# A change to a kernel

A Trainium2 kernel in raw Bass. Each change is traced through the code before it is run; then its result is given, and at the end why.

## The inputs

The reference program's inputs, by name, type and shape:

~~~text
x: float32 [64, 32, 512]
cond_128: float32 [64, 128]
fside_S_0: float32 [32]
L0_cond_W0: float32 [128, 128]
L0_cond_b0: float32 [128]
L0_cond_W1: float32 [128, 128]
L0_cond_b1: float32 [128]
L0_cond_W2: float32 [128, 8]
L0_cond_b2: float32 [8]
L0_cond_weight: float32 [8, 32, 32, 1]
L0_cond_bias_k: float32 [8, 32]
L0_attn_Wq: float32 [512, 512]
L0_attn_Wkv: float32 [512, 32]
L0_attn_Wo: float32 [512, 512]
L0_cond2_weight: float32 [32, 8, 9]
L0_cond2_c_weight: float32 [32, 128]
L0_ffn_W_org: float32 [512, 512]
L0_ffn_lora_down: float32 [8, 512, 64]
L0_ffn_lora_up: float32 [8, 64, 512]
L0_ffn_lora_keys: float32 [8, 128]
L0_ffn_Wq: float32 [128, 512]
~~~

## The kernel

This version passes the check below. Parts that the changes do not touch are left out, as marked.

~~~python
import concourse.bass as bass
from concourse import mybir
from contextlib import ExitStack
F32 = mybir.dt.float32
F32R = mybir.dt.float32r
ALU = mybir.AluOpType
ACT = mybir.ActivationFunctionType
AX = mybir.AxisListType
P = 128
BATCH, SEQ, DIM = 64, 32, 512
TOK = BATCH * SEQ
GROUPS = 8
GT = TOK // GROUPS
GB = GT // SEQ
NQ = GT // P
PH = DIM // P
HEADS, HD = 32, 16
HC = P // HD
PAIRS = GB // 2
EXPERTS, RANK = 8, 64
MIX = 8
HI, LO = 0, 1
# ... lines 23 to 32 left out
KEEP_AT, KEEP_N = columns(KEEP)
WEIGHTS = ["wq", "wo", "wd", "worg", "wu"]
def build(nc, x_d, start_d, keep_d, kvc_d, w_d, swap_d, out_d):
    ctx = ExitStack()
    with ctx:
        def sb(name, shape, dt=F32):
            return ctx.enter_context(nc.sbuf_tensor(name, shape, dt))
        def sem(name):
            return ctx.enter_context(nc.semaphore(name))
        W = {n: sb(n, [P, 2, PH, DIM], F32R) for n in WEIGHTS}
        wkv = sb("wkv", [P, 2, PH, 4, 2 * HD], F32R)
        wconv = sb("wconv", [P, 2, 3, P], F32R)
        keep = sb("keep", [P, KEEP_N])
        c1_y = sb("c1_y", [P, 2, PH, GT], F32R)
        o_h = sb("o_h", [P, 2, PH, GT], F32R)
        q_x = sb("q_x", [P, 2, PH * GT], F32R)
        kdiag = sb("kdiag", [P, 2, HC, GT], F32R)
# ... lines 50 to 55 stand in the diff
        soft = sb("soft", [P, 5, DIM])
        aggb = sb("aggb", [P, TOK])
        ctxb = sb("ctxb", [P, BATCH])
        mixd = sb("mixd", [P, 2, NQ, 4, SEQ], F32R)
        mix_att = sb("mix_att", [P, BATCH // 4, MIX])
        mix_a = sb("mix_a", [P, NQ, SEQ])
        mix_hl = sb("mix_hl", [P, 2, NQ, SEQ], F32R)
        smx = sb("smx", [P, PAIRS, 2 * HC])
        ssum = sb("ssum", [P, PAIRS, 2 * HC])
        srec = sb("srec", [P, PAIRS, 2 * HC])
        ysum = sb("ysum", [P, PH, GB])
        co = sb("co", [P, 4, GB * EXPERTS])
        comx = sb("comx", [P, 3, GB])
        coef = sb("coef", [P, 2, EXPERTS // 2, GB])
        attd = sb("attd", [P, BATCH // 4])
        mixs = sb("mixs", [P, 24])
        keep_bank = sb("keep_bank", [P, SEQ * MIX])
        hmlp = aggb[:, 0:2 * BATCH].rearrange("p (a b) -> p a b", a=2)
        diag_att = aggb[:, DIM:DIM + BATCH // 4 * MIX]
        start = soft[:, 3:5, :].rearrange("p a b -> p (a b)")
        def st(name):
            a, b = START_AT[name]
            return start[:, a:b]
# ... lines 79 to 81 left out
        def q_half(s, k):
            return q_x[:, s, :].rearrange("p (b c s) -> p b c s", b=GB, c=PH)[:, :, 2 * k:2 * k + 2, :]
# ... lines 84 to 87 left out
        def yt_view(q):
            return ytbank[q].rearrange("p (b t o) -> p b t o", b=4, t=PH)
        def y_part(s, q):
            return c1_y[:, s, :, q * P:(q + 1) * P].rearrange("p t (o b) -> p b t o", b=4)
        ones = kp("ones")
        kvt = tmp[:, 0, 0:GT]
        kv_hl = soft[:, 3, :].bitcast(F32R).rearrange("p (s n) -> p s n", s=2)
        vnat = tmp[:, 1, :]
        kv_in = tmp[:, 0, 0:128].rearrange("p (t n) -> p t n", t=PH)
        def pb(name, banks=1):
            return ctx.enter_context(nc.psum_tensor(name, [P, banks, DIM], F32))
        feat, score, aux = pb("feat", 2), pb("score", 2), pb("aux", 2)
        rows = [pb(f"rows{q}") for q in range(NQ)]
        feat, sc = [feat[:, k, :] for k in range(2)], [score[:, k, :] for k in range(2)]
        row = [r[:, 0, :] for r in rows]
        small = aux[:, 1, :]
        ybank = [aux[:, 0, :], feat[0]]
# ... lines 105 to 111 stand in the diff
        out_done = [sem(f"out_done{q}") for q in range(NQ)]
        zeroed = sem("zeroed")
        w_hi, w_lo, kvc_hi, kvc_lo = sem("w_hi"), sem("w_lo"), sem("kvc_hi"), sem("kvc_lo")
        mlp_mm, mlp_act, mixs_dve, mixs_exp, bank_kept = (sem("mlp_mm"), sem("mlp_act"), sem("mixs_dve"),
                                                          sem("mixs_exp"), sem("bank_kept"))
        ctx_mm, ctx_done = sem("ctx_mm"), sem("ctx_done")
        agg_outer, agg_mm, agg_done = sem("agg_outer"), sem("agg_mm"), sem("agg_done")
        mix_prod, mix_red, mix_split, mix_ready = (sem("mix_prod"), sem("mix_red"), sem("mix_split"),
                                                   sem("mix_ready"))
        x_hi, x_lo = sem("x_hi"), sem("x_lo")
        c1_mm, c1_t, c1_hi, c1_lo = sem("c1_mm"), sem("c1_t"), sem("c1_hi"), sem("c1_lo")
        kv_mm, kv_t, kv_hi, kv_lo, v_tr, v_ready = (sem("kv_mm"), sem("kv_t"), sem("kv_hi"), sem("kv_lo"),
                                                    sem("v_tr"), sem("v_ready"))
        q_mm, q_hi, q_lo = sem("q_mm"), sem("q_hi"), sem("q_lo")
        s_mm, s_bias, s_max, s_sub, s_exp, s_sum, s_rec, s_norm, s_tr, p_hi, p_lo = (
            sem("s_mm"), sem("s_bias"), sem("s_max"), sem("s_sub"), sem("s_exp"), sem("s_sum"),
            sem("s_rec"), sem("s_norm"), sem("s_tr"), sem("p_hi"), sem("p_lo"))
        av_mm, o_hi, o_lo = sem("av_mm"), sem("o_hi"), sem("o_lo")
        wo_mm, x1_add = sem("wo_mm"), sem("x1_add")
        xph_hi, xph_lo = sem("xph_hi"), sem("xph_lo")
        y_mm, y_t, yt_mm, y_sum, y_hi, y_lo = sem("y_mm"), sem("y_t"), sem("yt_mm"), sem("y_sum"), sem("y_hi"), sem("y_lo")
        co_mm, co_dve, co_exp = sem("co_mm"), sem("co_dve"), sem("co_exp")
        h_mm, h_t, h_hi, h_lo = sem("h_mm"), sem("h_t"), sem("h_hi"), sem("h_lo")
        out_mm, out_add = sem("out_mm"), sem("out_add")
        swap_out = [sem(f"swap_out{q}") for q in range(NQ)]
        swap_rows = [swap_d[q].rearrange("t i m j -> (i m) t j") for q in range(NQ)]
        swap_cols = [swap_d[q].rearrange("t i m j -> (t i) (m j)") for q in range(NQ)]
# ... lines 139 to 174 stand in the diff
            def load_x(g):
                sp.dma_start(xin[:].rearrange("p (q c) -> p q c", q=NQ),
# ... lines 177 to 189 stand in the diff
                    sp.dma_start(out_g[:, bass.ds(b, 1), q].squeeze(1), x1[:, q, :]).then_inc(out_done[q], 16)
                for q in range(NQ):
# ... lines 192 to 217 stand in the diff
        @block.tensor
        def _(pe):
            def split_mm(out, a_hi, a_lo, b_hi, b_lo, first, last):
                pe.matmul(out, a_hi, b_hi, start=first, stop=False)
                pe.matmul(out, a_hi, b_lo, start=False, stop=False)
                return pe.matmul(out, a_lo, b_hi, start=False, stop=last)
            pe.wait_ge(zeroed, 3)
            pe.wait_ge(start_in, 16)
            pe.matmul(small[:, 0:BATCH], st("w0"), st("condT"), start=True, stop=True).then_inc(mlp_mm, 1)
            pe.matmul(sc[0][:, 0:BATCH], st("cwT"), st("condT"), start=True, stop=True).then_inc(ctx_mm, 1)
            pe.wait_ge(mlp_act, 1)
            pe.matmul(small[:, 0:BATCH], st("w1"), hmlp[:, 0, :], start=True, stop=True).then_inc(mlp_mm, 1)
            pe.wait_ge(mlp_act, 2)
            pe.matmul(small[0:BATCH, 0:MIX], hmlp[:, 1, :], st("w2"), start=True, stop=True).then_inc(mlp_mm, 1)
            pe.wait_ge(mixs_dve, 7)
            pe.matmul(small[:, 0:NB4 * MIX], st("sel")[0:BATCH, :], diag_att[0:BATCH, :],
                      start=True, stop=True).then_inc(mlp_mm, 1)
            def agg_part(c):
                pe.wait_ge(agg_outer, c + 1)
                if c == 0:
                    pe.wait_ge(keep_in, 16)
                    pe.wait_ge(ctx_done, 1)
                if c >= 2:
                    pe.wait_ge(agg_done, c - 1)
                pe.matmul(sc[c % 2], ones, soft[:, c % 2, :], start=True, stop=True).then_inc(agg_mm, 1)
            def mix(g):
                pe.wait_ge(x_hi, g + 1)
                pe.wait_ge(x_lo, NQ * (g + 1))
                pe.wait_ge(mix_ready, g + 1)
                for k in range(2):
                    for t in range(2 * k, 2 * k + 2):
                        for q in range(NQ):
# ... lines 250 to 252 left out
                            mm = split_mm(feat[k][:, at:at + P], xs[HI], xs[LO], ms[HI], ms[LO], True, True)
                    mm.then_inc(c1_mm, 1)
            def kv_and_q(g):
                pe.wait_ge(kvc_hi, 1)
                pe.wait_ge(kvc_lo, 1)
                for t in range(PH):
# ... lines 259 to 262 left out
                    mm = split_mm(small[:, 0:GT], ws[HI], ws[LO], c1_y[:, HI, t, :], c1_y[:, LO, t, :],
                                  t == 0, t == PH - 1)
                mm.then_inc(kv_mm, 1)
                pe.wait_ge(w_hi, PH)
                pe.wait_ge(w_lo, PH)
                for c in range(PH):
                    for t in range(PH):
                        ws = [W["wq"][:, s, t, c * P:(c + 1) * P] for s in (HI, LO)]
                        at = (c % 2) * GT
                        mm = split_mm(feat[c // 2][:, at:at + GT], ws[HI], ws[LO],
                                      c1_y[:, HI, t, :], c1_y[:, LO, t, :], t == 0, t == PH - 1)
                    if c % 2:
                        mm.then_inc(q_mm, 1)
            def scores(g, p):
# ... lines 277 to 282 left out
                for b in (2 * p, 2 * p + 1):
# ... lines 284 to 286 left out
                    mm = split_mm(sc[p % 2][:, at:at + GT], qs[HI], qs[LO], ks[HI], ks[LO], True, True)
                mm.then_inc(s_mm, 1)
            def attend(b):
                pe.wait_ge(v_ready, b + 1)
                for q in range(NQ):
                    pe.wait_ge(p_hi, PAIRS * b + 2 * q + 2)
                    pe.wait_ge(p_lo, PAIRS * b + 2 * q + 2)
                    for m in range(4):
# ... lines 295 to 297 left out
                        mm = split_mm(avbank[q][:, m // 2, m % 2 * GT:(m % 2 + 1) * GT],
                                      vs[HI], vs[LO], ps[HI], ps[LO], True, True)
                    mm.then_inc(av_mm, 1)
            def out_proj(b):
                pe.wait_ge(w_hi, 2 * PH)
                pe.wait_ge(w_lo, 2 * PH)
                for q in range(NQ):
                    pe.wait_ge(o_hi, 2 * (NQ * b + q + 1))
                    pe.wait_ge(o_lo, 2 * (NQ * b + q + 1))
                    for c in range(PH):
                        os = [o_h[:, s, c, q * P:(q + 1) * P] for s in (HI, LO)]
                        mm = split_mm(row[q], os[HI], os[LO], W["wo"][:, HI, c, :], W["wo"][:, LO, c, :],
                                      c == 0, c == PH - 1)
                    mm.then_inc(wo_mm, 1)
            def conv(b, with_front):
                for q in range(NQ):
                    pe.wait_ge(xph_hi, NQ * b + q + 1)
                    pe.wait_ge(xph_lo, NQ * b + q + 1)
                    if q == 1 and with_front:
                        pe.wait_ge(q_hi, 2 * (b + 1) + 1)
                        pe.wait_ge(q_lo, 2 * (b + 1) + 1)
                    for k in range(3):
                        xs = [xphase[:, s, 4 * q:4 * q + 4, k:k + P] for s in (HI, LO)]
                        mm = split_mm(ybank[q], wconv[:, HI, k, :], wconv[:, LO, k, :], xs[HI], xs[LO],
                                      k == 0, k == 2)
                    mm.then_inc(y_mm, 1)
            def transpose_y(b, with_front):
                for q in range(NQ):
# ... lines 326 to 328 left out
                    for m in range(4):
                        mm = pe.transpose(ytbank[q][:, m * P:(m + 1) * P], tmp[:, q, m * P:(m + 1) * P], kp("ident"))
                    mm.then_inc(yt_mm, 1)
            def coef_query(b):
                pe.wait_ge(y_sum, NQ * (b + 1))
                for t in range(PH):
                    mm = pe.matmul(small[:, 0:GB], kp("wq2")[:, t * P:(t + 1) * P], ysum[:, t, :],
                                   start=(t == 0), stop=(t == PH - 1))
                mm.then_inc(co_mm, 1)
            def coef_scores(b):
                pe.wait_ge(co_dve, CO * b + 2)
                pe.matmul(small[:, 64:64 + GB * EXPERTS], ones, co[:, 1, :], start=True, stop=True)\
                  .then_inc(co_mm, 1)
            def lora_down(b, k):
                pe.wait_ge(w_hi, 3 * PH)
                pe.wait_ge(w_lo, 3 * PH)
                pe.wait_ge(y_hi, NQ * (b + 1))
                pe.wait_ge(y_lo, NQ * (b + 1))
                for e in (2 * k, 2 * k + 1):
                    for t in range(PH):
                        ws = [W["wd"][:, s, t, e * P:(e + 1) * P] for s in (HI, LO)]
                        at = (e % 2) * GT
# ... lines 351 to 360 stand in the diff
                             t == 0, False)
# ... lines 362 to 378 stand in the diff
                if p == 0:
                    pe.wait_ge(agg_done, 4)
                scores(0, p)
            with pe.Fori(1, GROUPS) as g:
                attend(g - 1)
                mix(g)
                out_proj(g - 1)
                kv_and_q(g)
                conv(g - 1, True)
                scores(g, 0)
# ... lines 389 to 424 stand in the diff
                copy(q_x[:, HI, :], xin[:]).then_inc(x_hi, 1)
            def aggb_copy(c):
                act.wait_ge(agg_mm, c + 1)
                copy(aggb[:, c * DIM:(c + 1) * DIM], sc[c % 2]).then_inc(agg_done, 1)
            def c1_split(g):
                for k in range(2):
# ... lines 431 to 442 stand in the diff
            def probs_split(g, p):
                act.wait_ge(s_tr, PAIRS * g + p + 1)
                copy(probsT[:, HI, 2 * p:2 * p + 2].rearrange("p a b c -> p (a b c)"),
                     soft[:, 3 + p % 2, :]).then_inc(p_hi, 1)
            def o_split(b):
                for q in range(NQ):
# ... lines 449 to 463 stand in the diff
                               scale=1.0 / (SEQ * 128.0 ** 0.5)).then_inc(co_exp, 1)
            def h_split(b):
                for k in range(2):
# ... lines 467 to 540 stand in the diff
                return pool.tensor_tensor(out, whole, hi.bitcast(F32), ALU.subtract)
            pool.memset(kdiag[:].bitcast(F32).rearrange("p a b c -> p (a b c)"), 0.0).then_inc(zeroed, 1)
            pool.memset(vdiag[:].bitcast(F32).rearrange("p s b z c d -> p (s b z c d)"), 0.0).then_inc(zeroed, 1)
            pool.memset(xphase[:, :, :, 0:P + 2:P + 1].bitcast(F32), 0.0).then_inc(zeroed, 1)
            def split_weight(n):
                pool.wait_ge(w_hi, n + 1)
                pool.wait_ge(w_lo, n)
                w = W[WEIGHTS[n // PH]]
                lo_of(w[:, LO, n % PH, :], stage(n), w[:, HI, n % PH, :]).then_inc(w_lo, 1)
            def x_split(g):
                pool.wait_ge(x_hi, g + 1)
                for q in range(NQ):
                    sl = slice(q * DIM, (q + 1) * DIM)
                    lo_of(q_x[:, LO, sl], xin[:, sl], q_x[:, HI, sl]).then_inc(x_lo, 1)
            def mix_product(g):
                for q in range(NQ):
                    last = pool.tensor_tensor(
# ... lines 558 to 561 left out
            def mix_diag(g):
                pool.wait_ge(mix_split, 2 * (g + 1))
                pool.tensor_tensor(
                    mixd[:].rearrange("p s q m o -> p (s q) m o"),
                    mix_hl[:].bitcast(F32).rearrange("p s q o -> p (s q) o").unsqueeze(2)
                    .to_broadcast((P, 2 * NQ, 4, SEQ)),
                    kp("lane").unsqueeze(1).unsqueeze(3).to_broadcast((P, 2 * NQ, 4, SEQ)),
                    ALU.mult).then_inc(mix_ready, 1)
            def c1_split(g):
                for k in range(2):
                    pool.wait_ge(c1_hi, 2 * g + k + 1)
                    sl = [c1_y[:, s, 2 * k:2 * k + 2, :].rearrange("p a b -> p (a b)") for s in (HI, LO)]
                    lo_of(sl[LO], tmp[:, k, :], sl[HI]).then_inc(c1_lo, 1)
            def v_spread(g):
                pool.wait_ge(zeroed, 3)
# ... lines 577 to 583 left out
            def heads(ap):
                return ap.rearrange("p (h k) -> p h k", k=SEQ)
            def s_subtract(g, p):
                pool.wait_ge(s_max, PAIRS * g + p + 1)
# ... lines 588 to 590 left out
            def s_normalize(g, p):
                pool.wait_ge(s_rec, PAIRS * g + p + 1)
                s = heads(soft[:, p % 3, :])
                pool.tensor_tensor(s, s, srec[:, p, :].unsqueeze(2).to_broadcast((P, 2 * HC, SEQ)),
                                   ALU.mult).then_inc(s_norm, 1)
            def xph_split(b):
                for q in range(NQ):
                    pool.wait_ge(xph_hi, NQ * b + q + 1)
                    lo_of(xphase[:, LO, 4 * q:4 * q + 4, 1:P + 1],
                          xin[:, q * DIM:(q + 1) * DIM].rearrange("p (b j) -> p b j", b=4),
                          xphase[:, HI, 4 * q:4 * q + 4, 1:P + 1]).then_inc(xph_lo, 1)
            def h_split(b):
                for k in range(2):
                    pool.wait_ge(h_hi, 2 * b + k + 1)
                    sl = [o_h[:, s, 2 * k:2 * k + 2, :].rearrange("p a b -> p (a b)") for s in (HI, LO)]
                    lo_of(sl[LO], tmp[:, k, :], sl[HI]).then_inc(h_lo, 1)
            pool.wait_ge(kvc_hi, 1)
            lo_of(wkv[:, LO], kv_in.unsqueeze(2).to_broadcast((P, PH, 4, 2 * HD)), wkv[:, HI])
# ... lines 609 to 630 stand in the diff
            s_normalize(0, 0)
            s_subtract(0, 2)
            s_normalize(0, 1)
# ... lines 634 to 649 stand in the diff
                s_subtract(g, 2)
                s_normalize(g, 1)
                s_subtract(g, 3)
                s_normalize(g, 2)
                h_split(g - 1)
                s_normalize(g, 3)
                if not last:
                    pool.wait_ge(s_tr, PAIRS * g + 2)
                    mix_product(g + 1).then_inc(mix_prod, 1)
                    x_split(g + 1)
                    mix_diag(g + 1)
            with pool.Fori(1, GROUPS - 1) as g:
                body(g, False)
            body(GROUPS - 1, True)
            b = GROUPS - 1
            xph_split(b)
            h_split(b)
        @block.vector
        def _(dve):
            add, sub, mult = ALU.add, ALU.subtract, ALU.mult
            def heads(ap):
                return ap.rearrange("p (h k) -> p h k", k=SEQ)
            def split_weight(n):
                dve.wait_ge(w_hi, n + 1)
                w = W[WEIGHTS[n // PH]]
                dve.tensor_tensor(w[:, LO, n % PH, :], stage(n), w[:, HI, n % PH, :].bitcast(F32), sub)\
                   .then_inc(w_lo, 1)
            dve.wait_ge(start_in, 16)
            dve.tensor_copy(keep_bank[:], st("bank_w")).then_inc(bank_kept, 1)
            dve.wait_ge(ctx_mm, 1)
            dve.tensor_scalar(ctxb[:], sc[0][:, 0:BATCH], st("fside"), None, add).then_inc(ctx_done, 1)
# ... lines 681 to 683 left out
            dve.wait_ge(mlp_mm, 3)
            dve.tensor_tensor(lg[:, 0:MIX], small[0:B, 0:MIX], st("b2")[0:B, :], add).then_inc(mixs_dve, 1)
            dve.wait_ge(mixs_dve, 1)
            dve.tensor_reduce(lg[:, 16:17], lg[:, 0:MIX], AX.X, ALU.max).then_inc(mixs_dve, 1)
            dve.wait_ge(mixs_dve, 2)
            dve.tensor_scalar(lg[:, 0:MIX], lg[:, 0:MIX], lg[:, 16:17], None, sub).then_inc(mixs_dve, 1)
            dve.wait_ge(mixs_exp, 1)
            dve.tensor_reduce(lg[:, 17:18], lg[:, 8:8 + MIX], AX.X, add).then_inc(mixs_dve, 1)
            dve.wait_ge(mixs_dve, 4)
            dve.reciprocal(lg[:, 18:19], lg[:, 17:18]).then_inc(mixs_dve, 1)
            dve.wait_ge(mixs_dve, 5)
            dve.tensor_scalar(lg[:, 0:MIX], lg[:, 8:8 + MIX], lg[:, 18:19], None, mult).then_inc(mixs_dve, 1)
            dve.wait_ge(mixs_dve, 6)
            dve.tensor_tensor(diag_att[0:B, :].rearrange("p (q k) -> p q k", k=MIX),
                              lg[:, 0:MIX].unsqueeze(1).to_broadcast((B, NB4, MIX)),
                              st("qmask")[0:B, :].unsqueeze(2).to_broadcast((B, NB4, MIX)), mult)\
               .then_inc(mixs_dve, 1)
            dve.wait_ge(mlp_mm, 4)
            dve.tensor_copy(mix_att[:], small[:, 0:NB4 * MIX].rearrange("p (q k) -> p q k", k=MIX))\
               .then_inc(mixs_dve, 1)
            dve.wait_ge(mixs_dve, 8)
# ... lines 705 to 716 left out
            for q in range(NQ):
                last = dve.tensor_tensor(
# ... lines 719 to 739 left out
            def kv(g):
                dve.wait_ge(kv_mm, g + 1)
                dve.tensor_scalar(kvt, small[:, 0:GT], kp("kvscale"), None, mult).then_inc(kv_t, 1)
                dve.wait_ge(kv_hi, g + 1)
                dve.tensor_tensor(kv_hl[:, LO, :], kvt, kv_hl[:, HI, :].bitcast(F32), sub).then_inc(kv_lo, 1)
                dve.wait_ge(kv_lo, g + 1)
                dve.transpose(vnat, kv_hl.bitcast(F32).rearrange("p s n -> p (s n)")).then_inc(v_tr, 1)
            def q_rest(g):
                for k in range(2):
                    dve.wait_ge(q_hi, 2 * g + k + 1)
                    dve.tensor_tensor(q_half(LO, k), feat[k].rearrange("p (c b s) -> p b c s", c=2, b=GB),
                                      q_half(HI, k).bitcast(F32), sub).then_inc(q_lo, 1)
            def s_biased(g, p, first):
                n = PAIRS * g + p
                dve.wait_ge(s_mm, n + 1)
                if p == 3:
                    dve.wait_ge(s_tr, n - 2)
                elif not first:
                    dve.wait_ge(s_tr, PAIRS * g)
# ... lines 759 to 762 left out
                dve.tensor_reduce(smx[:, p, :], heads(s), AX.X, ALU.max).then_inc(s_max, 1)
            def s_total(g, p):
                n = PAIRS * g + p
                dve.wait_ge(s_exp, n + 1)
                dve.tensor_reduce(ssum[:, p, :], heads(soft[:, p % 3, :]), AX.X, add).then_inc(s_sum, 1)
                dve.wait_ge(s_sum, n + 1)
                dve.reciprocal(srec[:, p, :], ssum[:, p, :]).then_inc(s_rec, 1)
            def s_transpose(g, p, first):
# ... lines 771 to 774 left out
                dve.transpose(soft[:, 3 + p % 2, :], soft[:, p % 3, :]).then_inc(s_tr, 1)
            def probs_rest(g, p):
                dve.wait_ge(p_hi, PAIRS * g + p + 1)
                sl = [probsT[:, s, 2 * p:2 * p + 2].rearrange("p a b c -> p (a b c)") for s in (HI, LO)]
                dve.tensor_tensor(sl[LO], soft[:, 3 + p % 2, :], sl[HI].bitcast(F32), sub).then_inc(p_lo, 1)
            def o_rest(b):
                for q in range(NQ):
                    dve.wait_ge(o_hi, 2 * (NQ * b + q + 1))
                    for half in range(2):
                        dve.tensor_tensor(o_part(LO, half, q), av_part(half, q),
                                          o_part(HI, half, q).bitcast(F32), sub).then_inc(o_lo, 1)
            def attn_residual(b):
                for q in range(NQ):
                    dve.wait_ge(x1_in[q], 16 * (b + 1))
                    dve.wait_ge(wo_mm, NQ * b + q + 1)
                    dve.tensor_tensor(x1[:, q, :], row[q], x1[:, q, :], add).then_inc(x1_add, 1)
            def y_context(b, with_front):
                for q in range(NQ):
                    dve.wait_ge(y_mm, NQ * b + q + 1)
                    if with_front:
                        dve.wait_ge(c1_lo, 2 * (b + 2))
                        dve.wait_ge(v_ready, b + 2)
                    dve.tensor_tensor(
# ... lines 798 to 808 stand in the diff
            def coef_1(b):
                dve.wait_ge(co_mm, 2 * b + 1)
                dve.tensor_copy(co[:, 0, 0:GB], small[:, 0:GB]).then_inc(co_dve, 1)
                dve.wait_ge(co_dve, CO * b + 1)
                dve.tensor_tensor(co[:, 1, :].rearrange("p (b e) -> p b e", e=EXPERTS),
                                  co[:, 0, 0:GB].unsqueeze(2).to_broadcast((P, GB, EXPERTS)),
                                  kp("keysT").unsqueeze(1).to_broadcast((P, GB, EXPERTS)), mult)\
                   .then_inc(co_dve, 1)
            def coef_2(b):
                lg = small[:, 64:64 + GB * EXPERTS].rearrange("p (b e) -> p b e", e=EXPERTS)
                ex = co[:, 3, :].rearrange("p (b e) -> p b e", e=EXPERTS)
                dve.wait_ge(co_mm, 2 * b + 2)
                dve.tensor_reduce(comx[:, 0, :], lg, AX.X, ALU.max).then_inc(co_dve, 1)
                dve.wait_ge(co_dve, CO * b + 3)
                dve.tensor_tensor(co[:, 2, :].rearrange("p (b e) -> p b e", e=EXPERTS), lg,
                                  comx[:, 0, :].unsqueeze(2).to_broadcast((P, GB, EXPERTS)), sub)\
                   .then_inc(co_dve, 1)
                return ex
# ... lines 827 to 841 left out
            def hidden(b):
                for k in range(2):
                    dve.wait_ge(h_mm, 2 * b + k + 1)
                    dve.wait_ge(co_dve, CO * (b + 1))
                    dve.wait_ge(yt_mm, NQ * b + k + 1)
                    dve.tensor_tensor(
                        tmp[:, k, :].rearrange("p (e s b) -> p e s b", s=SEQ, b=4),
                        feat[k].rearrange("p (e s b) -> p e s b", s=SEQ, b=4),
                        coef[:, 1, 2 * k:2 * k + 2, :].rearrange("p e (q b) -> p (e q) b", b=4).unsqueeze(2)
                        .to_broadcast((P, 2 * NQ, SEQ, 4)), mult)\
                       .then_inc(h_t, 1)
            def out_residual(b):
                for q in range(NQ):
                    dve.wait_ge(out_mm, NQ * b + q + 1)
# ... lines 856 to 861 stand in the diff
            s_biased(0, 1, True)
            s_total(0, 0)
            s_biased(0, 2, True)
            s_total(0, 1)
            s_transpose(0, 0, True)
            s_biased(0, 3, True)
            s_total(0, 2)
            s_transpose(0, 1, True)
            probs_rest(0, 0)
            s_total(0, 3)
# ... lines 872 to 877 left out
            def body(g, last):
                o_rest(g - 1)
                c1_bias(g, False)
                attn_residual(g - 1)
                kv(g)
# ... lines 883 to 897 stand in the diff
                hidden(g - 1)
                probs_rest(g, 0)
                probs_rest(g, 1)
                s_total(g, 3)
                s_transpose(g, 2, False)
# ... lines 903 to 907 left out
                out_residual(g - 1)
            with dve.Fori(1, GROUPS - 1) as g:
                body(g, False)
            body(GROUPS - 1, True)
            b = GROUPS - 1
# ... lines 913 to 919 stand in the diff
            hidden(b)
            out_residual(b)
def kernel(**inputs):
    import numpy as np
    import concourse.bacc as bacc
# ... lines 925 to 927 left out
    J = DIM // PH
    def by_phase(rows):
        return rows.reshape(J, PH, -1)
    def cols_by_phase(m):
        return m.reshape(m.shape[0], J, PH).transpose(0, 2, 1).reshape(m.shape[0], DIM)
    def spread_rows(m, n=P):
        return np.broadcast_to(m.reshape(1, -1), (n, m.size))
    x = a["x"].reshape(BATCH // 4, 4, SEQ, DIM).transpose(0, 2, 1, 3).reshape(TOK, DIM)
# ... lines 936 to 972 left out
    start = dict(
        sel=sel, qmask=qmask, condT=a["cond_128"].T, w0=a["L0_cond_W0"], w1=a["L0_cond_W1"], w2=a["L0_cond_W2"],
        b0=a["L0_cond_b0"].reshape(P, 1), b1=a["L0_cond_b1"].reshape(P, 1), b2=spread_rows(a["L0_cond_b2"]),
# ... lines 976 to 979 left out
    keep = dict(
# ... lines 981 to 1003 left out
~~~

## The check

Each version is built for the chip and then run in the instruction-level simulator with its race detector on. The run must end, and the outputs must be finite and agree with the reference within bounds. A version can fail by a data race, a semaphore race, a deadlock, NaN or inf, wrong values, a read of memory that it has not written, or a refusal by the build. The simulator fills memory that was never written with NaN and refuses most reads of bytes that still belong to an earlier tile.

## Change 1, to the kernel above

~~~diff
--- before.py
+++ after.py
@@ -50,6 +50,7 @@
         vdiag = sb("vdiag", [P, 2, GB, 2, 4, HD], F32R)
         probsT = sb("probsT", [P, 2, GB, HC, SEQ], F32R)
         xphase = sb("xphase", [P, 2, GB, P + 2], F32R)
+        staging = sb("staging", [P, 3, DIM])
         xin = sb("xin", [P, NQ * DIM])
         x1 = sb("x1", [P, NQ, DIM])
         tmp = sb("tmp", [P, 2, DIM])
@@ -105,7 +106,7 @@
         ytbank = [feat[1], aux[:, 0, :]]
         avbank = [score, aux]
         start_in, keep_in, kvc_in = sem("start_in"), sem("keep_in"), sem("kvc_in")
-        stage_in = [sem(f"stage_in{u}") for u in range(3)]
+        stage_in = [sem(f"stage_in{u}") for u in range(5)]
         x_in, x1_in = sem("x_in"), [sem(f"x1_in{q}") for q in range(NQ)]
         k_spread = sem("k_spread")
         xph_in = [sem(f"xph_in{q}") for q in range(NQ)]
@@ -139,36 +140,26 @@
         x_g = x_d.rearrange("(g q p) c -> p g q c", q=NQ, p=P)
         out_g = out_d.rearrange("(g q p) c -> p g q c", q=NQ, p=P)
         NW = len(WEIGHTS) * PH
-        EARLY = 12
-        def slot_of(n):
-            return n % 3 if n < EARLY else n % 2
+        SLOTS = 5
         def stage(n):
-            u = slot_of(n)
-            return soft[:, 2, :] if u == 2 else x1[:, u, :]
-        def stage_count(n):
-            return sum(1 for m in range(n + 1) if slot_of(m) == slot_of(n))
+            u = n % SLOTS
+            return staging[:, u, :] if u < 3 else x1[:, u - 3, :]
         NB4 = BATCH // 4
         CO = 9
         block = ctx.enter_context(nc.Block())
         @block.sync
         def _(sp):
             sp.dma_start(start[:, 0:START_N], start_d).then_inc(start_in, 16)
-            sp.dma_start(xin[:].rearrange("p (q c) -> p q c", q=NQ), x_g[:, 0]).then_inc(x_in, 16)
-            sp.dma_start(keep[:], keep_d).then_inc(keep_in, 16)
-            sp.dma_start(tmp[:, 0, :], kvc_d).then_inc(kvc_in, 16)
             def load_weight(n):
-                prev = [m for m in range(n) if slot_of(m) == slot_of(n)]
-                if prev:
-                    sp.wait_ge(w_hi, prev[-1] + 1)
-                    sp.wait_ge(w_lo, prev[-1] + 1)
+                if n >= SLOTS:
+                    sp.wait_ge(w_hi, n - SLOTS + 1)
+                    sp.wait_ge(w_lo, n - SLOTS + 1)
                 name, c = WEIGHTS[n // PH], n % PH
-                sp.dma_start(stage(n), w_d[name][:, c * DIM:(c + 1) * DIM]).then_inc(stage_in[slot_of(n)], 16)
-            def spread_k(g):
-                if type(g) is int and g == 0:
-                    sp.wait_ge(zeroed, 3)
+                sp.dma_start(stage(n), w_d[name][:, c * DIM:(c + 1) * DIM]).then_inc(stage_in[n % SLOTS], 16)
+            def spread_k(g, heads):
                 sp.wait_ge(kv_hi, g + 1)
                 sp.wait_ge(kv_lo, g + 1)
-                for h in range(HC):
+                for h in heads:
                     src = 32 * (h % 4)
                     sp.dma_start(kdiag[HD * h:HD * (h + 1), :, h, :].bitcast(F32),
                                  kv_hl[src:src + HD, :, :].bitcast(F32)).then_inc(k_spread, 16)
@@ -177,13 +168,15 @@
                              x_g[:, bass.ds(g, 1)].squeeze(1)).then_inc(x_in, 16)
             def load_x1(g, q):
                 sp.dma_start(x1[:, q, :], x_g[:, bass.ds(g, 1), q].squeeze(1)).then_inc(x1_in[q], 16)
-            def by_phase(b):
+            def by_phase(b, g=None):
                 for q in range(NQ):
                     sp.wait_ge(x1_add, NQ * b + q + 1)
                     sp.dma_start(swap_rows[q], x1[:, q, :].rearrange("p (t j) -> p t j", t=PH)).then_inc(swap_out[q], 16)
                 for q in range(NQ):
                     sp.wait_ge(swap_out[q], 16 * (b + 1))
                     sp.dma_start(xin[:, q * DIM:(q + 1) * DIM], swap_cols[q]).then_inc(xph_in[q], 16)
+                    if g is not None:
+                        spread_k(g, range(3) if q == 0 else range(3, HC))
             def store(b, last):
                 for q in range(NQ):
                     sp.wait_ge(out_add, NQ * b + q + 1)
@@ -192,26 +185,26 @@
                     sp.wait_ge(out_done[q], 16 * (b + 1))
                     if not last:
                         load_x1(b + 1, q)
-            for n in range(NW):
+            for n in range(17):
                 load_weight(n)
-                if n == 11:
-                    spread_k(0)
-                    sp.wait_ge(x_hi, 1)
-                    sp.wait_ge(x_lo, NQ)
-                    load_x(1)
+            sp.wait_ge(x_hi, 1)
+            sp.wait_ge(x_lo, NQ)
+            load_x(1)
+            sp.wait_ge(zeroed, 3)
+            spread_k(0, range(HC))
+            for n in range(17, NW):
+                load_weight(n)
             sp.wait_ge(w_hi, NW)
             sp.wait_ge(w_lo, NW)
             for q in range(NQ):
                 load_x1(0, q)
             with sp.Fori(1, GROUPS - 1) as g:
-                by_phase(g - 1)
-                spread_k(g)
+                by_phase(g - 1, g)
                 sp.wait_ge(xph_hi, NQ * g)
                 sp.wait_ge(xph_lo, NQ * g)
                 load_x(g + 1)
                 store(g - 1, False)
-            by_phase(GROUPS - 2)
-            spread_k(GROUPS - 1)
+            by_phase(GROUPS - 2, GROUPS - 1)
             store(GROUPS - 2, False)
             by_phase(GROUPS - 1)
             store(GROUPS - 1, True)
@@ -351,10 +344,12 @@
                         mm = split_mm(feat[k][:, at:at + GT], ws[HI], ws[LO],
                                       c1_y[:, HI, t, :], c1_y[:, LO, t, :], t == 0, t == PH - 1)
                 mm.then_inc(h_mm, 1)
-            def base(q):
+            def base(b, q):
                 if q == 0:
                     pe.wait_ge(w_hi, 4 * PH)
                     pe.wait_ge(w_lo, 4 * PH)
+                pe.wait_ge(y_hi, NQ * b + q + 1)
+                pe.wait_ge(y_lo, NQ * b + q + 1)
                 for t in range(PH):
                     ys = [c1_y[:, s, t, q * P:(q + 1) * P] for s in (HI, LO)]
                     split_mm(row[q], ys[HI], ys[LO], W["worg"][:, HI, t, :], W["worg"][:, LO, t, :],
@@ -362,17 +357,18 @@
             def lora_up(b):
                 pe.wait_ge(w_hi, 5 * PH)
                 pe.wait_ge(w_lo, 5 * PH)
-                pe.wait_ge(h_hi, 2 * (b + 1))
-                pe.wait_ge(h_lo, 2 * (b + 1))
-                for q in range(NQ):
-                    for e in range(PH):
-                        hs = [o_h[:, s, e, q * P:(q + 1) * P] for s in (HI, LO)]
-                        mm = split_mm(row[q], hs[HI], hs[LO], W["wu"][:, HI, e, :], W["wu"][:, LO, e, :],
-                                      False, e == PH - 1)
-                    mm.then_inc(out_mm, 1)
-            agg_part(0)
+                for k in range(2):
+                    pe.wait_ge(h_hi, 2 * b + k + 1)
+                    pe.wait_ge(h_lo, 2 * b + k + 1)
+                    for q in range(NQ):
+                        for e in (2 * k, 2 * k + 1):
+                            hs = [o_h[:, s, e, q * P:(q + 1) * P] for s in (HI, LO)]
+                            mm = split_mm(row[q], hs[HI], hs[LO], W["wu"][:, HI, e, :], W["wu"][:, LO, e, :],
+                                          False, e == PH - 1)
+                        if k == 1:
+                            mm.then_inc(out_mm, 1)
             mix(0)
-            for c in range(1, 4):
+            for c in range(4):
                 agg_part(c)
             kv_and_q(0)
             for p in range(PAIRS):
@@ -389,36 +385,35 @@
                 scores(g, 1)
                 transpose_y(g - 1, True)
                 scores(g, 2)
+                base(g - 1, 0)
                 scores(g, 3)
+                base(g - 1, 1)
                 coef_query(g - 1)
                 lora_down(g - 1, 0)
                 coef_scores(g - 1)
                 lora_down(g - 1, 1)
-                base(0)
-                base(1)
                 lora_up(g - 1)
             b = GROUPS - 1
             attend(b)
             out_proj(b)
             conv(b, False)
             transpose_y(b, False)
+            base(b, 0)
+            base(b, 1)
             coef_query(b)
             lora_down(b, 0)
             coef_scores(b)
             lora_down(b, 1)
-            base(0)
-            base(1)
             lora_up(b)
         @block.scalar
         def _(act):
             def copy(out, in_):
                 return act.activation(out, in_, ACT.Copy)
-            act.wait_ge(mlp_mm, 1)
-            act.activation(hmlp[:, 0, :], small[:, 0:BATCH], ACT.Gelu, bias=st("b0")).then_inc(mlp_act, 1)
-            act.wait_ge(mlp_mm, 2)
-            act.activation(hmlp[:, 1, :], small[:, 0:BATCH], ACT.Gelu, bias=st("b1")).then_inc(mlp_act, 1)
+            act.dma_start(xin[:].rearrange("p (q c) -> p q c", q=NQ), x_g[:, 0]).then_inc(x_in, 16)
+            act.dma_start(tmp[:, 0, :], kvc_d).then_inc(kvc_in, 16)
+            act.dma_start(keep[:], keep_d).then_inc(keep_in, 16)
             def split_weight(n):
-                act.wait_ge(stage_in[slot_of(n)], 16 * stage_count(n))
+                act.wait_ge(stage_in[n % SLOTS], 16 * (n // SLOTS + 1))
                 copy(W[WEIGHTS[n // PH]][:, HI, n % PH, :], stage(n)).then_inc(w_hi, 1)
             def x_split(g):
                 act.wait_ge(x_in, 16 * (g + 1))
@@ -431,12 +426,12 @@
                     act.wait_ge(c1_t, 2 * g + k + 1)
                     copy(c1_y[:, HI, 2 * k:2 * k + 2, :].rearrange("p a b -> p (a b)"),
                          tmp[:, k, :]).then_inc(c1_hi, 1)
-            def kvq_split(g):
+            def kv_split(g):
                 act.wait_ge(kv_t, g + 1)
                 copy(kv_hl[:, HI, :], kvt).then_inc(kv_hi, 1)
-                for k in range(2):
-                    act.wait_ge(q_mm, 2 * g + k + 1)
-                    copy(q_half(HI, k), feat[k].rearrange("p (c b s) -> p b c s", c=2, b=GB)).then_inc(q_hi, 1)
+            def q_split(g, k):
+                act.wait_ge(q_mm, 2 * g + k + 1)
+                copy(q_half(HI, k), feat[k].rearrange("p (c b s) -> p b c s", c=2, b=GB)).then_inc(q_hi, 1)
             def exp(g, p):
                 act.wait_ge(s_sub, PAIRS * g + p + 1)
                 act.activation(soft[:, p % 3, :], soft[:, p % 3, :], ACT.Exp).then_inc(s_exp, 1)
@@ -449,15 +444,13 @@
                     act.wait_ge(av_mm, NQ * b + q + 1)
                     for half in range(2):
                         copy(o_part(HI, half, q), av_part(half, q)).then_inc(o_hi, 1)
-            def xph_split(b):
-                for q in range(NQ):
-                    act.wait_ge(xph_in[q], 16 * (b + 1))
-                    copy(xphase[:, HI, 4 * q:4 * q + 4, 1:P + 1],
-                         xin[:, q * DIM:(q + 1) * DIM].rearrange("p (b j) -> p b j", b=4)).then_inc(xph_hi, 1)
-            def y_split(b):
-                for q in range(NQ):
-                    act.wait_ge(yt_mm, NQ * b + q + 1)
-                    copy(y_part(HI, q), yt_view(q)).then_inc(y_hi, 1)
+            def xph_split(b, q):
+                act.wait_ge(xph_in[q], 16 * (b + 1))
+                copy(xphase[:, HI, 4 * q:4 * q + 4, 1:P + 1],
+                     xin[:, q * DIM:(q + 1) * DIM].rearrange("p (b j) -> p b j", b=4)).then_inc(xph_hi, 1)
+            def y_split(b, q):
+                act.wait_ge(yt_mm, NQ * b + q + 1)
+                copy(y_part(HI, q), yt_view(q)).then_inc(y_hi, 1)
             def coef_exp(b):
                 act.wait_ge(co_dve, CO * b + 4)
                 act.activation(co[:, 3, :], co[:, 2, :], ACT.Exp,
@@ -467,74 +460,77 @@
                     act.wait_ge(h_t, 2 * b + k + 1)
                     copy(o_h[:, HI, 2 * k:2 * k + 2, :].rearrange("p a b -> p (a b)"),
                          tmp[:, k, :]).then_inc(h_hi, 1)
+            def front_and_back(g):
+                b = g - 1
+                o_split(b)
+                c1_split(g)
+                kv_split(g)
+                q_split(g, 0)
+                xph_split(b, 0)
+                q_split(g, 1)
+                xph_split(b, 1)
+                y_split(b, 0)
+                exp(g, 0)
+                y_split(b, 1)
+                exp(g, 1)
+                exp(g, 2)
+                probs_split(g, 0)
+                coef_exp(b)
+                probs_split(g, 1)
+                exp(g, 3)
+                h_split(b)
+                probs_split(g, 2)
+                probs_split(g, 3)
             act.wait_ge(kvc_in, 16)
             copy(wkv[:, HI], kv_in.unsqueeze(2).to_broadcast((P, PH, 4, 2 * HD)))
             copy(wconv[:, HI].rearrange("p a b -> p (a b)"), tmp[:, 0, 128:512]).then_inc(kvc_hi, 1)
+            act.wait_ge(mlp_mm, 1)
+            act.activation(hmlp[:, 0, :], small[:, 0:BATCH], ACT.Gelu, bias=st("b0")).then_inc(mlp_act, 1)
+            split_weight(0)
+            act.wait_ge(mlp_mm, 2)
+            act.activation(hmlp[:, 1, :], small[:, 0:BATCH], ACT.Gelu, bias=st("b1")).then_inc(mlp_act, 1)
+            split_weight(1)
             x_split(0)
-            for n in range(3):
-                split_weight(n)
+            split_weight(2)
             act.wait_ge(mixs_dve, 3)
             act.activation(mixs[0:BATCH, 8:8 + MIX], mixs[0:BATCH, 0:MIX], ACT.Exp).then_inc(mixs_exp, 1)
-            split_weight(3)
+            for n in range(3, 9):
+                split_weight(n)
             aggb_copy(0)
             c1_split(0)
-            for n in range(PH, 2 * PH):
+            for n in range(9, 12):
                 split_weight(n)
             for c in range(1, 4):
                 aggb_copy(c)
-            kvq_split(0)
-            for n in range(2 * PH, EARLY):
+            kv_split(0)
+            for n in range(12, 17):
                 split_weight(n)
+            q_split(0, 0)
+            q_split(0, 1)
             exp(0, 0)
             exp(0, 1)
+            act.wait_ge(s_mm, PAIRS)
+            x_split(1)
             exp(0, 2)
             probs_split(0, 0)
             exp(0, 3)
             probs_split(0, 1)
             probs_split(0, 2)
             probs_split(0, 3)
-            for n in range(EARLY, NW):
+            for n in range(17, NW):
                 split_weight(n)
-            act.wait_ge(s_mm, PAIRS)
-            x_split(1)
             with act.Fori(1, GROUPS - 1) as g:
-                o_split(g - 1)
-                c1_split(g)
-                kvq_split(g)
-                xph_split(g - 1)
-                exp(g, 0)
-                y_split(g - 1)
-                exp(g, 1)
-                exp(g, 2)
-                probs_split(g, 0)
-                exp(g, 3)
-                coef_exp(g - 1)
-                probs_split(g, 1)
-                h_split(g - 1)
-                probs_split(g, 2)
-                probs_split(g, 3)
+                front_and_back(g)
                 x_split(g + 1)
-            g = GROUPS - 1
-            o_split(g - 1)
-            c1_split(g)
-            kvq_split(g)
-            xph_split(g - 1)
-            exp(g, 0)
-            y_split(g - 1)
-            exp(g, 1)
-            exp(g, 2)
-            probs_split(g, 0)
-            exp(g, 3)
-            coef_exp(g - 1)
-            probs_split(g, 1)
-            h_split(g - 1)
-            probs_split(g, 2)
-            probs_split(g, 3)
-            o_split(g)
-            xph_split(g)
-            y_split(g)
-            coef_exp(g)
-            h_split(g)
+            front_and_back(GROUPS - 1)
+            b = GROUPS - 1
+            o_split(b)
+            for q in range(NQ):
+                xph_split(b, q)
+            for q in range(NQ):
+                y_split(b, q)
+            coef_exp(b)
+            h_split(b)
         @block.gpsimd
         def _(pool):
             def lo_of(out, whole, hi):
@@ -609,22 +605,24 @@
             lo_of(wconv[:, LO].rearrange("p a b -> p (a b)"), tmp[:, 0, 128:512],
                   wconv[:, HI].rearrange("p a b -> p (a b)")).then_inc(kvc_lo, 1)
             x_split(0)
+            for n in range(PH, 8):
+                split_weight(n)
+            pool.wait_ge(keep_in, 16)
+            mix_diag(0)
+            pool.wait_ge(mixs_dve, 10)
             for c in range(4):
-                pool.wait_ge(mixs_dve, 10)
-                pool.wait_ge(mix_red, 1)
                 if c >= 2:
                     pool.wait_ge(agg_mm, c - 1)
                 pool.tensor_tensor(
                     soft[:, c % 2, :].rearrange("p (q n) -> p q n", q=4),
                     attd[:, 4 * c:4 * c + 4].unsqueeze(2).to_broadcast((P, 4, P)),
                     st("bank_bias").unsqueeze(1).to_broadcast((P, 4, P)), ALU.mult).then_inc(agg_outer, 1)
-                if c == 0:
-                    mix_diag(0)
-            c1_split(0)
-            for n in range(PH, 2 * PH):
+                if c == 1:
+                    c1_split(0)
+            for n in range(8, 12):
                 split_weight(n)
             v_spread(0)
-            for n in range(2 * PH, EARLY):
+            for n in range(12, 16):
                 split_weight(n)
             s_subtract(0, 0)
             s_subtract(0, 1)
@@ -634,16 +632,16 @@
             s_subtract(0, 3)
             s_normalize(0, 2)
             s_normalize(0, 3)
+            x_split(1)
             pool.wait_ge(s_tr, 2)
             mix_product(1).then_inc(mix_prod, 1)
-            for n in range(EARLY, NW):
+            mix_diag(1)
+            for n in range(16, NW):
                 split_weight(n)
-            x_split(1)
-            mix_diag(1)
             def body(g, last):
                 c1_split(g)
+                xph_split(g - 1)
                 v_spread(g)
-                xph_split(g - 1)
                 s_subtract(g, 0)
                 s_subtract(g, 1)
                 s_normalize(g, 0)
@@ -798,11 +796,12 @@
                         tmp[:, q, :].rearrange("p (b j) -> p b j", b=4), ybank[q].rearrange("p (b j) -> p b j", b=4),
                         ctxb[:, bass.ds(b * GB + 4 * q, 4)].unsqueeze(2).to_broadcast((P, 4, P)), add)\
                        .then_inc(y_t, 1)
-            def y_rest(b):
-                for q in range(NQ):
-                    dve.wait_ge(yt_mm, NQ * b + q + 1)
-                    dve.wait_ge(y_hi, NQ * b + q + 1)
-                    dve.tensor_tensor(y_part(LO, q), yt_view(q), y_part(HI, q).bitcast(F32), sub).then_inc(y_lo, 1)
+            def y_rest(b, q):
+                dve.wait_ge(yt_mm, NQ * b + q + 1)
+                dve.wait_ge(y_hi, NQ * b + q + 1)
+                dve.tensor_tensor(y_part(LO, q), yt_view(q), y_part(HI, q).bitcast(F32), sub).then_inc(y_lo, 1)
+            def y_total(b):
+                for q in range(NQ):
                     dve.tensor_reduce(ysum[:, :, 4 * q:4 * q + 4],
                                       ytbank[q].rearrange("p (b t o) -> p t b o", b=4, t=PH), AX.X, add)\
                        .then_inc(y_sum, 1)
@@ -856,6 +855,7 @@
                     dve.wait_ge(xph_in[q], 16 * (b + 1))
                     dve.tensor_tensor(x1[:, q, :], row[q], x1[:, q, :], add).then_inc(out_add, 1)
             c1_bias(0, True)
+            dve.wait_ge(keep_in, 16)
             kv(0)
             q_rest(0)
             s_biased(0, 0, True)
@@ -883,15 +883,17 @@
                 q_rest(g)
                 y_context(g - 1, True)
                 s_biased(g, 0, False)
+                y_rest(g - 1, 0)
                 s_biased(g, 1, False)
-                y_rest(g - 1)
+                y_rest(g - 1, 1)
+                y_total(g - 1)
+                s_total(g, 0)
                 s_biased(g, 2, False)
-                s_total(g, 0)
                 coef_1(g - 1)
                 s_total(g, 1)
                 s_transpose(g, 0, False)
+                coef_2(g - 1)
                 s_biased(g, 3, False)
-                coef_2(g - 1)
                 s_transpose(g, 1, False)
                 s_total(g, 2)
                 coef_3(g - 1)
@@ -913,7 +915,9 @@
             o_rest(b)
             attn_residual(b)
             y_context(b, False)
-            y_rest(b)
+            y_rest(b, 0)
+            y_rest(b, 1)
+            y_total(b)
             coef_1(b)
             coef_2(b)
             coef_3(b)
~~~

### Trace

1. The diff, in its order.
   - `staging` adds [P, 3, 512] fp32, 6 KiB per partition. `stage_in` grows to 5, and slots become staging 0–2 plus x1 0–1.
   - SP: the x, keep and kvc loads move to the ACT queue. `load_weight` waits on n−5. `spread_k` takes a head range and enters `by_phase`. `load_x(1)` moves ahead of `spread_k(0)`.
   - PE: `base(b, q)` moves between scores and gains y waits. `lora_up` is split by k. `agg_part(0)` follows `mix(0)`.
   - ACT: new start order, split `kvq_split`, `xph_split` and `y_split` per q, `x_split(1)` before `exp(0, 2)`, `coef_exp` earlier.
   - Pool: `mix_diag(0)` before the outers, the `mix_red` wait gone, weights regrouped, `xph_split` before `v_spread`.
   - DVE: a `keep_in` wait, `y_rest` per q with `y_total`, `s_total(g, 0)` and `coef_2` earlier.

2. Space. The named tensors with `staging` come to 206848 bytes. The Trainium skill's SBUF page gives about 208 KiB usable, leaving about 6,000 bytes for `keep`. KEEP's columns are left out. The uses printed (`ones` 128, `ident` 128, `wq2` 512, `keysT` 8, `kvscale`, `lane`) are near 3.1 KiB. No overflow shows, though the total cannot be completed.

3. Can a weight slot be overwritten early? Load 5 reuses slot 0 after `w_hi` 1 and `w_lo` 1; load 12 reuses slot 2 after 8 and 8; load 19 reuses slot 4 after 15 and 15. ACT waits `16 * (n // SLOTS + 1)`: n=5 gives 32, n=19 gives 64. Each slot has one load in flight. `w_lo` is incremented in order, since Pool waits `w_lo >= n`. x1 receives `load_x1(0, q)` only after both reach 20. Closed.

4. Does the start deadlock? ACT splits 0–2 without needing any low half, does the mix exponential, then splits 3–8. Load 8 needs `w_lo` 4, the share left to DVE (the call lines are left out, but Pool starts at PH). Pool's 4–7 need `w_hi` 8, supplied before `aggb_copy(0)`. Pool then does `mix_diag(0)`, PE does `mix(0)` and `agg_part(0)`, and ACT gets `agg_mm` 1.
   Pool's `c1_split(0)` after outer 1 needs `c1_hi` 2, which ACT gives right after `aggb_copy(0)`. `agg_part(2)` needs `agg_done` 1, already given. ACT's 9–11 need loads up to `w_lo` 7, and Pool has made 8. ACT's 12–16 need `w_lo` 12, from Pool's 8–11. No cycle.

5. Does dropping `pool.wait_ge(mix_red, 1)` expose `soft`? `mix_diag(0)` now comes first and waits `mix_split` 2. The split reads what the reduction wrote, so both lie behind it, and `mixs_dve` 10 is still waited for `attd`. `lane` is covered by the new `keep_in` wait. DVE's `c1_bias(0, True)` precedes its own `keep_in` wait, but it needs `c1_mm`, hence `mix_ready`, hence Pool's wait. Start data in `soft[:, 3]` are read by the outers before `agg_mm` 4, and `kv_split(0)` follows `aggb_copy(3)`.

6. Does `x_split(1)` before `exp(0, 2)` hang or clobber q? It overwrites `q_x`, which group 0's scores read; `act.wait_ge(s_mm, PAIRS)` stands directly before it. Scores 3 reuses `sc[1]`, drained by `s_biased(0, 1)`, which needs no later exponential. `load_x(1)` is issued ahead of the spread and waits `x_hi` 1 and `x_lo` 2, so xin is free. Pool's `x_split(1)` waits `x_hi` 2. Then `mix_diag(1)` needs `mix_split` 4 from DVE's left-out lines; the printed lines give DVE no need of Pool's weights 16–19, which is all that was moved behind it.

7. Is `spread_k` inside `by_phase` safe? For g=1, `kdiag` is overwritten after `x1_add` 1 and 2, so after `out_proj(0)`, which PE issues after group 0's scores. Heads 0–2 and 3–7 sum to the same 128 on `k_spread`. SP now waits `kv_hi` 2 before waiting `swap_out[1]`. ACT's `kv_split(1)` precedes any `xph_split(0, q)`, and DVE's `kv(1)` follows `attn_residual(0)` without needing xph. No circle. xin is free, because PE's `mix(1)` waited both x splits before the projection.

8. Does `base` overwrite `row[q]` while the residual reads it? At g=1 `base(0, 0)` comes after conv, which waits `xph_hi` 1 and 2. Those follow the swap, and the swap follows `x1_add`. So DVE has read both rows. Its c1_y columns are covered by `y_hi`/`y_lo` at `NQ * b + q + 1`: 1 and 2 at b=0, 15 and 16 at b=7.
   Could it hang scores 3? DVE runs `s_biased(g, 0)`, `y_rest(b, 0)`, `s_biased(g, 1)`, `y_rest(b, 1)`, needing only scores 0 and 1 and the transposes, all before `base(b, 0)`. ACT reaches both `y_split`s after `exp(g, 0)` at most. Closed.

9. `lora_up` by halves: for k=0, e is 0 and 1 in both rows, and for k=1, 2 and 3. Waits run 2b+1 then 2b+2, stop falls at e=3, and `out_mm` fires once per q. The rows are separate banks, and the only start is in `base`, so the has_written rule on the PSUM page is kept.

10. PSUM for xph and y. ACT now does `xph_split(b, 0)` before `q_split(g, 1)`, so xph no longer proves feat[1] drained. Does `transpose_y` write feat[1] too soon? It must read tmp that `y_context` makes, and DVE issues `y_context` after `q_rest`, whose second half waits `q_hi` 2g+2. Its guard lines are left out, but `y_t` carries that order. For feat[0], conv at q=1 waits `q_hi` and `q_lo` itself. `y_total` reads feat[1] and aux[0] after both `y_hi` counts, and `coef_query` waits `y_sum` before `lora_down` writes.

11. Steady order. DVE's `coef_2` needs `coef_scores`, which needs `coef_1` and `lora_down(b, 0)`; PE has scores 3 issued before. ACT's `coef_exp` waits `co_dve` 9b+4, made by `coef_2`, ahead of `s_biased(g, 3)` and `s_transpose(g, 1)`. `probs_split(g, 1)` and `exp(g, 3)` then follow. `s_total(g, 3)` is after `hidden` on DVE and needs only that exponential. Pool's `xph_split` before `v_spread` needs `xph_hi`, which the `v_ready` of that `v_spread` does not gate; `y_context` waits for `v_ready` later. In the tail, both `y_rest` calls precede `coef_1`, matching PE.

12. Forecast: no fault follows from the printed lines. The riskiest new access is `base` into `row[q]`, closed by conv's `xph_hi` wait behind `x1_add`. What remains is hidden guards and the size of `keep`, so a pass is expected.

Verdict before the run: it passes the check (chance of passing: 77 in 100).

### Result

The version passed the check.

## Why change 1 passed

A near version failed with a data race:

~~~text
RaceCondition: Single-core race (core 0)
READ(keep) without proper synchronization with prior op WRITE(keep) that updates keep_in to 16, but this READ only waited on keep_in >= 0. The prior op is SDMA packets on HWDGE queue of Activation (qActDynamicHW) engines 0,1,2,3,4,5,6,7,8,9,10,11,12,13,14,15 (#2 on engine 0).
Prior Instruction I-990 : ACT DMACopy out=[dt.float32@keep_set:[[1043, 128], [1, 1043]]] in=[dt.float32@in_keep_set:[[1043, 128], [1, 1043]]] queue=qActDynamicHW mode=Copy oob_is_err=True cce_op=AluOpType.bypass single_packet=False ant_dge_precooked=True  update:S[keep_in]+=16
[cut]
~~~

From that version to this one:

~~~diff
--- before.py
+++ after.py
@@ -608,4 +608,5 @@
             for n in range(PH, 8):
                 split_weight(n)
+            pool.wait_ge(keep_in, 16)
             mix_diag(0)
             pool.wait_ge(mixs_dve, 10)
@@ -855,4 +856,5 @@
                     dve.tensor_tensor(x1[:, q, :], row[q], x1[:, q, :], add).then_inc(out_add, 1)
             c1_bias(0, True)
+            dve.wait_ge(keep_in, 16)
             kv(0)
             q_rest(0)
~~~

The easiest place to break was the first read of `keep`. `mix_diag(0)` multiplies by `kp("lane")` on Pool. The passing kernel issued the `keep` load on SP ahead of the kvc load, and Pool passes `pool.wait_ge(kvc_hi, 1)`, which ACT raises after its `kvc_in` wait. The Trainium skill's DMA page says a semaphore increment lands only after earlier writes from that SDMA engine. Both loads span 128 partitions, so by that page each uses 16 engines. That order likely protected the read before, though the left-out lines may also hold waits.

The change issues `act.dma_start(keep[:], keep_d)` after the kvc load, so `kvc_in` no longer covers `keep`. PE's own `keep_in` wait, in `agg_part(0)`, now follows `mix(0)`, which needs `mix_ready` from Pool.

`pool.wait_ge(keep_in, 16)` directly before `mix_diag(0)` restores the order. The near version lacked it and DVE's wait. Its message names the ACT-queue write of `keep` and a read that "only waited on keep_in >= 0". The part shown does not print the reader; the Pool `lane` read is likely. For DVE, `kv(0)` also waits `kv_mm`, which PE raises after its own `keep_in` wait. Neither wait was run alone.

The trace in hindsight. Step 5 decided it: the new `keep_in` wait covers `lane`, and `c1_bias(0, True)` is ordered through `c1_mm` and `mix_ready`. It did not mention that issuing `keep` after kvc removed the likely earlier protection. One clause in step 10 is too strong: on ACT `xph_split(b, 1)` still follows `q_split(g, 1)`, so the second xph count, which conv waits for, still covers ACT's read of feat[1]; only the first count no longer does. The conclusion of that step stands.

Step 2 left the total open. The message gives `keep_d` 1043 columns; with the SBUF `keep` as wide, that is 4172 bytes, making 211020 of about 212,800. The build's acceptance settles the fit in this check. Step 6 relied partly on left-out DVE lines and step 10 on the left-out guard lines of PE's `transpose_y`; the pass shows no fault there in the simulator and says nothing of the chip.

To carry over. When a load moves to another queue or behind another load, list every engine's first read of its buffer and check for a wait on that load's own semaphore, or a traced chain from one, because an order implied by a later load's semaphore may be gone.
